# A change to a kernel

A Trainium2 kernel in raw Bass. Each change is traced through the code before it is run; then its result is given, and at the end why.

## The inputs

The reference program's inputs, by name, type and shape:

~~~text
x: float32 [12500, 32]
src: int32 [200000]
dst: int32 [200000]
edge_attr_3: float32 [200000, 3]
edge_attr_32: float32 [200000, 32]
edge_attr_4: float32 [200000, 4]
edge_attr_5: float32 [200000, 5]
edge_weight1: float32 [200000, 1]
L1_gnn_W: float32 [6, 8, 8]
L2_gnn_Wq: float32 [32, 32]
L2_gnn_Wk: float32 [32, 32]
L2_gnn_Wv: float32 [32, 32]
L2_gnn_Wo: float32 [32, 32]
L3_gnn_W1: float32 [32, 64]
L3_gnn_b1: float32 [64]
L3_gnn_W2: float32 [64, 256]
L3_gnn_b2: float32 [256]
L3_gnn_si_w0: float32 [8, 8]
L3_gnn_si_w1: float32 [8, 8]
~~~

## The kernel

This version passes the check below. Parts that the changes do not touch are left out, as marked.

~~~python
from contextlib import ExitStack
import numpy as np
import concourse.bass as bass
from concourse import mybir
F32 = mybir.dt.float32
BF16 = mybir.dt.bfloat16
I32 = mybir.dt.int32
ALU = mybir.AluOpType
ACT = mybir.ActivationFunctionType
AX = mybir.AxisListType.X
RMAX = bass.bass_isa.ReduceOp.max
P = 128
# ... lines 13 to 21 stand in the diff
S = NI * U
EP = S * ST
NOWHERE = 30000.0
SHK = 9
HEADS, DH = 4, 8
BIG = 1.0e30
FLOOR = -1.0e29
MLP = 64
# ... lines 30 to 40 left out
def back(here, before, u, skew):
    turn, slot = (here, u - skew) if u >= skew else (before, u - skew + U)
    return None if turn is None else (turn[0], turn[1], slot)
# ... lines 44 to 49 left out
def number(itg, u):
    return itg * U + u
def build(nc, t):
    with ExitStack() as ctx:
        def sb(name, shape, dt=F32):
            return ctx.enter_context(nc.sbuf_tensor(name, shape, dt))
        def sem(name):
            return ctx.enter_context(nc.semaphore(name))
        def table(name, rows, cols):
            return nc.dram_tensor(name, (rows, cols), F32, kind="Internal").ap()
        psum = ctx.enter_context(nc.psum_tensor("psum", [P, 8, 512], F32))
        acc = sb("acc", [P, NACC])
        peak = sb("peak", [P, NACC])
        X = sb("X", [P, NB, D])
        H = sb("H", [P, NB, D])
        Q = sb("Q", [P, NB, D])
        PROD0 = NB * 2 * D
        FEAT0 = PROD0 + 2 * T * SHK * D
# ... lines 68 to 77 stand in the diff
        base = sb("base", [P, S])
        span = sb("span", [P, S])
        start = sb("start", [P, S])
# ... lines 81 to 87 stand in the diff
        rows = sb("rows", [P, U, T, 64])
        sh = sb("sh", [P, U, T, SHK])
        msg = sb("msg", [P, U, T, 64])
        prod = peak[:, PROD0:FEAT0].rearrange("p (a t k) -> p a t k", a=2, t=T)
        w_fold = sb("w_fold", [96, 3, D])
# ... lines 93 to 100 stand in the diff
        w_exp = lent[0:96, CG:CG + EXP].rearrange("r (i o) -> r i o", i=6)
        sel8 = lent[0:8, CG + EXP:CG + EXP + 96]
        w_l1 = lent[0:8, CG + EXP + 96:CG + EXP + 144].rearrange("r (k o) -> r k o", k=6)
# ... lines 104 to 121 stand in the diff
        merge = sb("merge", [64, 2, W])
        w1 = sb("w1", [D, MLP])
# ... lines 124 to 128 left out
        feat = peak[0:D, FEAT0:HIDDEN0].rearrange("p (u e) -> p u e", u=U)
        hidden = peak[0:MLP + 1, HIDDEN0:HIDDEN0 + 2 * ST].rearrange("p (u e) -> p u e", u=2)
        source = peak[:, SRC0:SRC0 + U * T * 48].rearrange("p (u t f) -> p u t f", u=U, t=T)
        src_t = onehot_t[:, 1, 0:T * DH * 3].rearrange("p (t k) -> p t k", t=T)
        red = onehot_t[:, 2, 0:T * 6 * DH].rearrange("p (q o) -> p q o", o=DH)
        vec = onehot_t[:, 3, 0:T * DH * 3].rearrange("p (t o m) -> p t o m", t=T, m=3)
# ... lines 135 to 137 left out
        tab_q = table("tab_q", NACC, D)
# ... lines 139 to 159 left out
        at = sems("at", "qwin_loaded", "turned", "turned_copied", "query_ready", "score_step",
                  "score_ready", "parts_ready", "parts_turned", "parts_copied", "spread_ready",
                  "peak_ready", "peak_back", "diff_ready", "prob_ready", "msg_ready", "merge_step",
                  "merge_in", "mloc_ready", "merge_relu", "merge_exp", "merged",
                  "ht_ready", "ht_copied", "proj_ready", "proj_copied", "q_stored")
        cv = sems("cv", "agg_free", "sh_loaded", "feat_loaded", "hidden_ready", "hidden_relu",
                  "weights_ready", "scaled", "source_step", "prod_step", "msg_ready", "ht_ready", "ht_copied")
# ... lines 167 to 173 left out
        WSTEPS = 3
# ... lines 175 to 181 stand in the diff
            (w1[:, :], t["L3_gnn_W1"]), (b1[:, :], t["L3_gnn_b1"].rearrange("(m a) -> m a", a=1)),
# ... lines 183 to 191 left out
        def _(dve):
            V = nc.vector
            def step(ins):
                node.inc(ins)
            def settle():
                dve.wait_ge(node.sem, node.n)
            def do(ins):
                step(ins)
                settle()
# ... lines 201 to 205 left out
            V.tensor_scalar(base[:, :], base[:, :], -1.0, None, ALU.mult).then_inc(extremes, 1)
            dve.wait_ge(extremes_all, 2)
            do(V.tensor_scalar(base[:, :], base[:, :], -1.0, None, ALU.mult))
# ... lines 209 to 219 stand in the diff
                got = psum[0:r, bank, 0:8 * k].rearrange("r (k o) -> r k o", k=k)
# ... lines 221 to 230 left out
            step(V.tensor_reduce(si_w[:, :], si_mask[:, :, :].rearrange("r i o -> r o i"), AX, ALU.add))
# ... lines 232 to 238 stand in the diff
                return x.unsqueeze(2).to_broadcast([P, NB, D])
# ... lines 240 to 272 left out
            def add_window(p, k, source, credit, bank, itg, it, u):
                g = number(itg, u)
                window = acc[0:k, bass.ds(window_column(it, u), W)]
                dve.wait_ge(p[source], g + 1 + credit)
                dve.wait_ge(p["agg_free"], g + 2)
                V.tensor_tensor(window, window, psum[0:k, bank + u % 2, 0:W],
                                ALU.add).then_inc(p["agg_free"], 1)
# ... lines 280 to 332 left out
            settle()
# ... lines 334 to 340 stand in the diff
                n = blocks_of(c)
# ... lines 342 to 345 left out
            step(V.tensor_tensor(X[:, :, :], X[:, :, :], H[:, :, :], ALU.add))
# ... lines 347 to 367 stand in the diff
                                ).then_inc(at["score_step"], 1)
                dve.wait_ge(at["score_step"], g * 4 + 3)
                V.tensor_copy(part[1], rest[:, :, :]).then_inc(at["score_step"], 1)
                dve.wait_ge(at["score_step"], g * 4 + 4)
                V.tensor_tensor(part[2], rest[:, :, :], part[1], ALU.subtract).then_inc(at["parts_ready"], 1)
            def at_peak(itg, it, u):
                g = number(itg, u)
# ... lines 375 to 388 stand in the diff
                V.tensor_tensor(diff[:, u, :, :].rearrange("p t h -> p (t h)"),
                                score[:, u, :, :].rearrange("p t h -> p (t h)"),
                                psum[:, 6, 0:T * HEADS], ALU.subtract).then_inc(at["diff_ready"], 1)
            def at_message(itg, it, u):
                g = number(itg, u)
# ... lines 394 to 410 stand in the diff
                dve.wait_ge(at["merge_exp"], g + 1)
                dve.wait_ge(at["merged"], g + 1)
                V.tensor_tensor(merge[:, 0, :], sums, mexp[:, 0, :], ALU.mult).then_inc(at["merge_step"], 1)
                dve.wait_ge(at["scattered"], g + 1 + U)
                V.tensor_tensor(merge[:, 1, :], psum[0:64, 7, 0:W], mexp[:, 1, :],
                                ALU.mult).then_inc(at["merge_step"], 1)
                dve.wait_ge(at["merge_step"], g * 3 + 4)
                V.tensor_tensor(sums, merge[:, 0, :], merge[:, 1, :], ALU.add).then_inc(at["merged"], 1)
# ... lines 419 to 434 stand in the diff
            do(V.tensor_scalar(peak[0:D, 0:NP], acc[D:2 * D, 0:NP], 1e-16, None, ALU.max))
# ... lines 436 to 448 left out
            for k, r in (("agg_free", 2), ("msg_ready", U), ("source_step", 1)):
                dve.sem_inc(cv[k], r)
            def cv_source(itg, it, u):
                g = number(itg, u)
                dve.wait_ge(cv["gathered"][u], (itg + 1) * 16 * T)
                dve.wait_ge(cv["sh_loaded"][u], (itg + 1) * 16)
                dve.wait_ge(cv["source_step"], g * 2 + 1)
                V.tensor_tensor(src_t[:, :, :].rearrange("p t (i m) -> p t i m", m=3),
# ... lines 457 to 473 stand in the diff
                    w[:, :, 0:192].rearrange("p t (i o) -> p t i o", o=DH),
                    source[:, u, :, 0:24].unsqueeze(3).to_broadcast([P, T, 24, DH]), ALU.mult)
                for m in range(3):
                    ins = V.tensor_tensor(
                        products[:, :, 192 + 64 * m:256 + 64 * m].rearrange("p t (i o) -> p t i o", o=DH),
# ... lines 479 to 506 stand in the diff
                dve.wait_ge(cv["post_ready"], c + 1)
# ... lines 508 to 513 left out
        def _(sp):
            sp.dma_start(rel[:, :, :].bitcast(I32), t["dst"]).then_inc(loaded_dst, 16)
# ... lines 516 to 522 stand in the diff
                             ).then_inc(p["idx_loaded"][u], 16)
# ... lines 524 to 528 left out
            for k in range(3):
                sp.wait_ge(node.sem, marks[f"prop{k}"])
                sp.dma_start(dram_nodes(tab[k]), flat(H)).then_inc(prop[k]["table_ready"], 16)
                every_supertile(lambda *a: load_idx(prop[k], "scattered", *a))
            sp.wait_ge(node.sem, marks["tp"])
            sp.dma_start(dram_nodes(tab_tp), flat(H)).then_inc(tp["table_ready"], 16)
            def tp_load(itg, it, u):
                load_idx(tp, "prod_ready", itg, it, u)
                sp.dma_start(sh[:, u, :, :], t["sh"][bass.ds(it * U + u, 1)].rearrange("a p t k -> (a p) t k")
# ... lines 538 to 544 stand in the diff
            sp.wait_ge(at["q_stored"], 32)
            with sp.Fori(0, n_sweeps) as w:
                sp.wait_ge(at["window_step"], (w + 1) * WSTEPS)
                sp.nop(nofuse=True)
                with sp.Fori(0, NI) as it:
                    for u in range(U):
                        load_idx(at, "msg_ready", w * NI + it, it, u)
                        col = sp.value_load(off[0:1, bass.ds(it * U + u, 1)], min_val=0, max_val=NP)
                        sp.dma_start(qwin[:, u, :], tab_q[bass.ds(col, W), :]).then_inc(at["qwin_loaded"][u], 16)
            sp.wait_ge(node.sem, marks["cv"])
# ... lines 555 to 562 left out
            sp.wait_ge(node.sem, marks["out"])
            sp.dma_start(dram_nodes(t["out"]), flat(X)).then_inc(stored, 16)
# ... lines 565 to 577 stand in the diff
                with pool.Fori(0, n_sweeps) as w:
                    with pool.Fori(0, NI) as it:
                        for u in range(U):
                            pool.wait_ge(p["idx_loaded"][u], (w * NI + it + 1) * 16)
# ... lines 582 to 587 left out
        @block.scalar
# ... lines 589 to 595 stand in the diff
                    act.nop(nofuse=True)
                    turn((w * NI, 0), None)
# ... lines 598 to 613 stand in the diff
                A.activation(stat[:, 2, :], stat[:, 1, :], ACT.Sqrt).then_inc(dev_ready, 1)
            deviation(0)
            for k in range(3):
                act.sem_inc(prop[k]["onehot_step"], 1)
# ... lines 618 to 623 left out
            act.sem_inc(tp["onehot_step"], 1)
            act.sem_inc(tp["fold_copied"], 2)
            def tp_turn(here, before):
                for u in range(U):
                    if a := back(here, before, u, 0):
                        make_onehot(tp, *a)
                    if a := back(here, before, u, 1):
# ... lines 631 to 633 left out
                        A.activation(fold_in[:, slot % 2, :], psum[0:96, slot % 2, 0:3 * W],
                                     ACT.Copy).then_inc(tp["fold_copied"], 1)
            act_sweeps(tp, tp_turn)
            deviation(2)
            def copy_turned_rows(p):
                for c in range(NQ):
                    act.wait_ge(p["ht_ready"], c + 1)
                    if c >= 2:
                        act.wait_ge(p["proj_ready" if p is at else "post_ready"], c - 1)
# ... lines 643 to 650 stand in the diff
                        g = number(a[0], a[2])
                        act.wait_ge(at["merge_step"], g * 3 + 2)
                        act.wait_ge(at["merged"], g + 1)
                        A.activation(mrelu[:, 0, :], mdiff[:, :], ACT.Relu, scale=-1.0)
                        A.activation(mrelu[:, 1, :], mdiff[:, :], ACT.Relu).then_inc(at["merge_relu"], 1)
# ... lines 656 to 681 stand in the diff
                for u in range(U):
                    if a := back(here, before, u, 0):
# ... lines 684 to 690 stand in the diff
                        act.wait_ge(cv["sh_loaded"][s], (a[0] + 1) * 16)
                        A.activation(source[:, s, :, 8:16], rows[:, s, :, 0:DH], ACT.Copy)
                        for j in range(T):
                            ins = A.activation(source[:, s, j, 16:48], rows[:, s, j, 0:D], ACT.Copy,
                                               scale=sh[:, s, j, 0:1])
                        ins.then_inc(cv["scaled"], 1)
            act.sem_inc(cv["hidden_relu"], 1)
            act.sem_inc(cv["onehot_step"], 1)
# ... lines 699 to 701 left out
        def _(pe):
            M = nc.tensor
            pe.wait_ge(loaded, 16 * len(loads))
            M.matmul(psum[0:96, 0, 0:48], sel8[:, :], w_l1[:, :, :].rearrange("i k o -> i (k o)"),
                     start=True, stop=True)
# ... lines 707 to 713 stand in the diff
                        ins = M.matmul(psum[:, c, j * k:(j + 1) * k], acc[0:k, c * BPC + j:NP:NB],
                                       times, start=True, stop=True)
                    ins.then_inc(p["post_ready"], 1)
            for k in range(3):
                p = prop[k]
                pe.sem_inc(p["scattered"], U)
                def turn(here, before):
                    for u in range(U):
                        if a := back(here, before, u, 0):
                            g = number(a[0], a[2])
                            pe.wait_ge(p["gathered"][u], (a[0] + 1) * 16 * T)
                            pe.wait_ge(p["onehot_step"], 2 * g + 3)
# ... lines 726 to 732 stand in the diff
                rows_of_acc(p, D + 1, ident[0:D + 1, 0:D + 1])
            pe.sem_inc(tp["scattered"], U)
            pe.sem_inc(tp["folded"], 2)
            def tp_turn(here, before):
                for u in range(U):
# ... lines 738 to 745 left out
                    if a := back(here, before, u, 0):
                        g, s = number(a[0], a[2]), a[2]
                        pe.wait_ge(tp["onehot_step"], 2 * g + 3)
                        pe.wait_ge(tp["prod_ready"], g + 1 + U)
                        pe.wait_ge(tp["fold_copied"], g + 1)
                        for c in range(3):
# ... lines 752 to 758 stand in the diff
            rows_of_acc(tp, D, ident[0:D, 0:D])
# ... lines 760 to 778 left out
            pe.sem_inc(at["scattered"], U)
# ... lines 780 to 817 stand in the diff
                        pe.wait_ge(at["diff_ready"], g + 1)
# ... lines 819 to 832 stand in the diff
            pe.wait_ge(node.sem, marks["at_normal"])
            rows_of_acc(at, D, w_o[:, :])
            pe.sem_inc(cv["scattered"], U)
            pe.sem_inc(cv["weights_ready"], 2)
            def cv_turn(here, before):
                for u in range(U):
                    if a := back(here, before, u, 0):
# ... lines 840 to 846 stand in the diff
                        pe.wait_ge(cv["hidden_relu"], g + 2)
                        pe.wait_ge(cv["msg_ready"], g - 1 + U)
# ... lines 849 to 852 left out
                    if a := back(here, before, u, 2):
                        g, s = number(a[0], a[2]), a[2]
                        pe.wait_ge(cv["msg_ready"], g + 1 + U)
# ... lines 856 to 862 stand in the diff
            sweeps(pe, n_sweeps, cv_turn)
# ... lines 864 to 936 left out
def kernel(**inputs):
# ... lines 938 to 948 left out
    arrays = {
# ... lines 950 to 952 left out
        "sh": _np.concatenate([edges("edge_weight1"), edges("edge_attr_3"), edges("edge_attr_5")], axis=-1),
# ... lines 954 to 960 stand in the diff
        arrays[name] = _np.asarray(inputs[name])
    nc = _bacc.Bacc("TRN2", target_bir_lowering=False, num_devices=1)
    t, ins = {}, {}
# ... lines 964 to 970 left out
~~~

## The check

Each version is built for the chip and then run in the instruction-level simulator with its race detector on. The run must end, and the outputs must be finite and agree with the reference within bounds. A version can fail by a data race, a semaphore race, a deadlock, NaN or inf, wrong values, a read of memory that it has not written, or a refusal by the build. The simulator fills memory that was never written with NaN and refuses most reads of bytes that still belong to an earlier tile.

## Change 1, to the kernel above

~~~diff
--- before.py
+++ after.py
@@ -13,9 +13,9 @@
 N, E, D = 12500, 200000, 32
 NB = -(-N // P)
 NP = NB * P
-W = 128
+W = 64
 NACC = NP + W
-T = 4
+T = 3
 ST = T * P
 U = 4
 NI = -(-E // (ST * U))
@@ -68,10 +68,10 @@
         HIDDEN0 = FEAT0 + U * ST
         SRC0 = HIDDEN0 + 2 * ST
         C = peak[:, 0:NB * D].rearrange("p (b f) -> p b f", b=NB)
-        psum16 = psum[:, 0, 0:256].bitcast(BF16)
+        psum16 = psum[:, 3, 0:256].bitcast(BF16)
         kv_rows = peak[:, 0:NB * 2 * D].rearrange("p (b f) -> p b f", b=NB)
         stat = sb("stat", [P, 4, NB])
-        iota = sb("iota", [P, W])
+        iota = sb("iota", [P, P])
         ident = sb("ident", [P, P])
         dst = sb("dst", [P, S, T])
         rel = sb("rel", [P, S, T])
@@ -81,7 +81,7 @@
         off = sb("off", [P, S], I32)
         reach = sb("reach", [P, 2])
         n_sweeps_i = sb("n_sweeps_i", [P, 1], I32)
-        onehot = sb("onehot", [P, U, T, W])
+        onehot = sb("onehot", [P, U, T, 2 * W])
         dist = sb("dist", [P, T * W])
         one = sb("one", [P, 1])
         idx = sb("idx", [P, U, T], I32)
@@ -93,8 +93,8 @@
         w_qkv = sb("w_qkv", [D, 3, D])
         w_o = sb("w_o", [D, D])
         ht = sb("ht", [D, 2, 4 * P])
-        pen = sb("pen", [P, U, ST])
-        onehot_t = sb("onehot_t", [P, U, ST])
+        pen = sb("pen", [2 * W, U, ST])
+        onehot_t = sb("onehot_t", [2 * W, U, ST])
         CG, EXP = 3 * 6 * D, 6 * D
         lent = onehot_t[:, :, :].rearrange("p u e -> p (u e)")
         cg = lent[0:96, 0:CG].rearrange("r (c i o) -> r c i o", c=3, i=6)
@@ -104,18 +104,19 @@
         si_mask = lent[0:D, CG + EXP + 144:CG + EXP + 208].rearrange("r (i o) -> r i o", i=2)
         si_exp = lent[0:D, CG + EXP + 208:CG + EXP + 272].rearrange("r (i o) -> r i o", i=2)
         fold_in = pen[0:96, 0:2, 0:3 * W]
-        qwin = sb("qwin", [P, U, D])
+        qwin = sb("qwin", [W, U, D])
         qk = sb("qk", [P, T, D])
         score = sb("score", [P, U, T, HEADS])
         diff = sb("diff", [P, U, T, HEADS])
-        masked = sb("masked", [P, NB])
+        masked = sb("masked", [P, 2 * P])
         parts = sb("parts", [P, 2, T, 3 * HEADS], BF16)
         rest = sb("rest", [P, T, HEADS])
         parts_t = sb("parts_t", [3 * HEADS, ST], BF16)
-        pick = sb("pick", [3 * HEADS, HEADS, P], BF16)
+        pick = sb("pick", [3 * HEADS, 2, 2 * W], BF16)
         ident16 = sb("ident16", [P, P], BF16)
-        mloc = sb("mloc", [P, 2, HEADS])
-        mrep = sb("mrep", [P, 64])
+        mloc = sb("mloc", [2 * W, 2, 2])
+        mrep = sb("mrep", [2 * W, 2, 64])
+        both = sb("both", [2 * W, W])
         mdiff = sb("mdiff", [64, W])
         mrelu = sb("mrelu", [64, 2, W])
         mexp = sb("mexp", [64, 2, W])
@@ -175,7 +176,7 @@
         loads = [
             (flat(X), dram_nodes(t["x"])),
             (ident[:, :], t["c_ident"]), (cg[:, :, :, :], t["c_cg"]), (sel8[:, :], t["c_sel"]),
-            (si_mask[:, :, :], t["c_si"]), (feat[0:3 * HEADS, 0, :], t["c_pick"]),
+            (si_mask[:, :, :], t["c_si"]), (feat[0:3 * HEADS, 0, 0:4 * W], t["c_pick"]),
             (w_l1[:, :, :], t["L1_gnn_W"].rearrange("k i o -> i k o")),
             (w_qkv[:, 0, :], t["L2_gnn_Wq"]), (w_qkv[:, 1, :], t["L2_gnn_Wk"]),
             (w_qkv[:, 2, :], t["L2_gnn_Wv"]), (w_o[:, :], t["L2_gnn_Wo"]),
@@ -209,11 +210,13 @@
             do(V.tensor_tensor(span[:, :], span[:, :], base[:, :], ALU.subtract))
             do(V.tensor_reduce(reach[:, 0:1], span[:, :], AX, ALU.max))
             dve.wait_ge(iota_ready, 1)
-            do(V.tensor_scalar(masked[:, 0:NB], iota[:, 0:NB], float(W), reach[:, 0:1], ALU.mult, ALU.is_le))
-            do(V.tensor_reduce(reach[:, 1:2], masked[:, 0:NB], AX, ALU.add))
+            do(V.tensor_scalar(masked[:, 0:P], iota[:, :], float(W), reach[:, 0:1], ALU.mult, ALU.is_le))
+            do(V.tensor_scalar(reach[:, 0:1], reach[:, 0:1], -float(P * W), None, ALU.add))
+            do(V.tensor_scalar(masked[:, P:2 * P], iota[:, :], float(W), reach[:, 0:1], ALU.mult, ALU.is_le))
+            do(V.tensor_reduce(reach[:, 1:2], masked[:, :], AX, ALU.add))
             do(V.tensor_copy(n_sweeps_i[:, :], reach[:, 1:2]))
             marks["n_sweeps"] = node.n
-            n_sweeps = dve.value_load(n_sweeps_i[0:1, 0:1], min_val=1, max_val=NB)
+            n_sweeps = dve.value_load(n_sweeps_i[0:1, 0:1], min_val=1, max_val=NP // W)
             dve.wait_ge(loaded, 16 * len(loads))
             dve.wait_ge(spread_w, 1)
             for mix, (w_rows, r, k, bank) in enumerate(((w_exp, 96, 6, 0), (si_exp, D, 2, 1))):
@@ -232,7 +235,9 @@
             step(V.tensor_scalar(alpha_i[:, :], ident[0:D, 0:D], ALPHA, None, ALU.mult))
             step(V.tensor_scalar(w2[:, 0:64], w2[:, 0:64], C110, None, ALU.mult))
             step(V.memset(one[:, :], 1.0))
-            step(V.tensor_copy(pick[:, :, :].rearrange("r h n -> r (h n)"), feat[0:3 * HEADS, 0, :]))
+            step(V.tensor_copy(pick[:, :, :].rearrange("r h n -> r (h n)"), feat[0:3 * HEADS, 0, 0:4 * W]))
+            step(V.tensor_tensor(both[:, :], ident[:, 0:W], ident[:, W:2 * W], ALU.add))
+            step(V.memset(mrep[:, :, :], 0.0))
             step(V.tensor_copy(ident16[:, :], ident[:, :]))
             step(V.memset(rows[:, :, :, D:D + 1], 1.0))
             def bnf(x):
@@ -334,7 +339,7 @@
             dve.wait_ge(tp["table_ready"], 16)
             layernorm(2)
             marks["at_rows"] = node.n
-            step(V.memset(rows[:, 0, 0, 0:D], 0.0))
+            step(V.memset(rows[0:W, 0, 0, 0:D], 0.0))
             settle()
             marks["q_zero"] = node.n
             for c in range(NQ):
@@ -347,21 +352,21 @@
             before_pass(64)
             dve.wait_ge(at["table_ready"], 16)
             do(V.memset(peak[0:64, :], FLOOR))
-            for k, r in (("score_ready", 1), ("peak_ready", 1), ("diff_ready", 1), ("msg_ready", U),
+            for k, r in (("score_ready", 2), ("peak_ready", 1), ("diff_ready", 1), ("msg_ready", U),
                          ("merge_step", 1), ("merge_in", 1), ("merged", 1), ("parts_ready", 2)):
                 dve.sem_inc(at[k], r)
             def at_score(itg, it, u):
                 g = number(itg, u)
                 dve.wait_ge(at["query_ready"], g + 1)
                 dve.wait_ge(at["gathered"][u], (itg + 1) * 16 * T)
-                V.tensor_tensor(qk[:, :, :], psum[:, 5, 0:T * D].rearrange("p (t f) -> p t f", t=T),
+                V.tensor_tensor(qk[:, :, :], psum[:, 4 + u % 2, 0:T * D].rearrange("p (t f) -> p t f", t=T),
                                 rows[:, u, :, 0:D], ALU.mult).then_inc(at["score_step"], 1)
                 dve.wait_ge(at["score_step"], g * 4 + 1)
                 V.tensor_reduce(score[:, u, :, :].rearrange("p t h -> p (t h)"),
                                 qk[:, :, :].rearrange("p t (h d) -> p (t h) d", h=HEADS),
                                 AX, ALU.add).then_inc(at["score_ready"], 1)
                 part = [parts[:, u % 2, :, k * HEADS:(k + 1) * HEADS] for k in range(3)]
-                dve.wait_ge(at["score_ready"], g + 2)
+                dve.wait_ge(at["score_ready"], g + 3)
                 V.tensor_copy(part[0], score[:, u, :, :]).then_inc(at["score_step"], 1)
                 dve.wait_ge(at["score_step"], g * 4 + 2)
                 V.tensor_tensor(rest[:, :, :], score[:, u, :, :], part[0], ALU.subtract
@@ -375,14 +380,17 @@
                 dve.wait_ge(at["spread_ready"], g + 2)
                 dve.wait_ge(at["turned_copied"], g + 2)
                 dve.nop(nofuse=True)
-                for h in range(HEADS):
-                    ins = V.tensor_tensor_reduce(psum[:, 1 + h, :], psum[:, 1 + h, :], pen[:, u, :], 1.0, FLOOR,
-                                                 ALU.add, ALU.max, mloc[:, u % 2, h:h + 1])
+                for k in range(2):
+                    ins = V.tensor_tensor_reduce(psum[:, 1 + k, 0:ST], psum[:, 1 + k, 0:ST], pen[:, u, :], 1.0, FLOOR,
+                                                 ALU.add, ALU.max, mloc[:, u % 2, k:k + 1])
                 ins.then_inc(at["mloc_ready"], 1)
                 dve.wait_ge(at["mloc_ready"], g + 1)
-                V.tensor_copy(mrep[:, :].rearrange("p (r h d) -> p r h d", r=2, h=HEADS),
-                              mloc[:, u % 2, :].unsqueeze(1).unsqueeze(3).to_broadcast([P, 2, HEADS, DH])
-                              ).then_inc(at["peak_ready"], 1)
+                for r in range(2):
+                    half = slice(r * W, (r + 1) * W)
+                    ins = V.tensor_copy(
+                        mrep[half, u % 2, :].rearrange("p (c k r d) -> p c k r d", c=2, k=2, r=2)[:, :, :, r, :],
+                        mloc[half, u % 2, :].unsqueeze(1).unsqueeze(3).to_broadcast([W, 2, 2, DH]))
+                ins.then_inc(at["peak_ready"], 1)
             def at_shift(itg, it, u):
                 g = number(itg, u)
                 dve.wait_ge(at["peak_back"], g + 1)
@@ -394,17 +402,19 @@
                 dve.wait_ge(at["prob_ready"], g + 1)
                 V.tensor_tensor(msg[:, u, :, 0:D], rows[:, u, :, D:2 * D], msg[:, u, :, D:2 * D],
                                 ALU.mult).then_inc(at["msg_ready"], 1)
-            def at_merge_peaks(itg, it, u):
+            def at_merge_diff(itg, it, u):
                 g = number(itg, u)
                 col = window_column(it, u)
-                running = peak[0:64, bass.ds(col, W)]
-                local = psum[0:64, 6, 128:256]
                 dve.wait_ge(at["peak_back"], g + 1)
                 dve.wait_ge(at["merge_in"], g + 1)
-                V.tensor_tensor(mdiff[:, :], running, local, ALU.subtract).then_inc(at["merge_step"], 1)
+                V.tensor_tensor(mdiff[:, :], peak[0:64, bass.ds(col, W)], psum[0:64, 6, W:2 * W],
+                                ALU.subtract).then_inc(at["merge_step"], 1)
+                return col
+            def at_merge_peaks(itg, it, u, col):
+                g = number(itg, u)
+                running = peak[0:64, bass.ds(col, W)]
                 dve.wait_ge(at["merge_step"], g * 3 + 2)
-                V.tensor_tensor(running, running, local, ALU.max).then_inc(at["merge_in"], 1)
-                return col
+                V.tensor_tensor(running, running, psum[0:64, 6, W:2 * W], ALU.max).then_inc(at["merge_in"], 1)
             def at_merge_sums(itg, it, u, col):
                 g = number(itg, u)
                 sums = acc[0:64, bass.ds(col, W)]
@@ -419,16 +429,19 @@
             def at_turn(here, before):
                 for u in range(U):
                     second, third, fourth = (back(here, before, u, k) for k in (2, 3, 4))
-                    if second:
-                        at_score(*second)
                     if fourth:
-                        col = at_merge_peaks(*fourth)
+                        col = at_merge_diff(*fourth)
                     if third:
                         at_peak(*third)
                     if fourth:
+                        at_merge_peaks(*fourth, col)
+                    if second:
+                        at_score(*second)
+                    if third:
+                        at_shift(*third)
+                    if fourth:
                         at_merge_sums(*fourth, col)
                     if third:
-                        at_shift(*third)
                         at_message(*third)
             windowed(at, at_turn)
             dve.wait_ge(at["done"], 1)
@@ -457,17 +470,18 @@
                                 rows[:, u, :, DH:D].rearrange("p t (i m) -> p t i m", m=3),
                                 sh[:, u, :, 1:4].unsqueeze(2).to_broadcast([P, T, DH, 3]),
                                 ALU.mult).then_inc(cv["source_step"], 1)
+            def cv_source_dots(itg, it, u):
+                g = number(itg, u)
                 dve.wait_ge(cv["source_step"], g * 2 + 2)
                 V.tensor_reduce(source[:, u, :, 0:DH], src_t[:, :, :].rearrange("p t (i m) -> p t i m", m=3),
                                 AX, ALU.add).then_inc(cv["source_step"], 1)
-            def cv_message(itg, it, u):
+            products = peak[:, PROD0:PROD0 + T * 384].rearrange("p (t k) -> p t k", t=T)
+            def cv_products(itg, it, u):
                 g = number(itg, u)
                 dve.wait_ge(cv["weights_ready"], g + 3)
                 dve.wait_ge(cv["source_step"], g * 2 + 3)
                 dve.wait_ge(cv["msg_ready"], g + U)
-                w = psum[:, 1 + 2 * (u % 2):3 + 2 * (u % 2), :].rearrange("p a (t k) -> p (a t) k", t=2)
-                products = peak[:, PROD0:PROD0 + T * 384].rearrange(
-                    "p (t k) -> p t k", t=T)
+                w = psum[:, 1 + 2 * (u % 2):3 + 2 * (u % 2), :].rearrange("p a (t k) -> p (a t) k", t=2)[:, 0:T, :]
                 dve.wait_ge(cv["scaled"], g + 1)
                 V.tensor_tensor(
                     products[:, :, 0:192].rearrange("p t (i o) -> p t i o", o=DH),
@@ -479,28 +493,39 @@
                         w[:, :, 192:256].rearrange("p t (i o) -> p t i o", o=DH),
                         source[:, u, :, 24 + m:48:3].unsqueeze(3).to_broadcast([P, T, DH, DH]), ALU.mult)
                 ins.then_inc(cv["prod_step"], 1)
-                dve.wait_ge(cv["prod_step"], g * 3 + 1)
-                V.tensor_reduce(red[:, :, :],
-                                products.rearrange("p t (g i o) -> p (t g) o i", g=6, o=DH),
+            def cv_sums(itg, it, u):
+                dve.wait_ge(cv["prod_step"], number(itg, u) * 3 + 1)
+                V.tensor_reduce(red[:, :, :], products.rearrange("p t (g i o) -> p (t g) o i", g=6, o=DH),
                                 AX, ALU.add).then_inc(cv["prod_step"], 1)
-                dve.wait_ge(cv["prod_step"], g * 3 + 2)
-                r = red[:, :, :].rearrange("p (t g) o -> p t g o", g=6)
-                V.tensor_tensor(vec[:, :, :, :], r[:, :, 1, :].unsqueeze(3).to_broadcast([P, T, DH, 3]),
+            sums = red[:, :, :].rearrange("p (t g) o -> p t g o", g=6)
+            def cv_scale(itg, it, u):
+                dve.wait_ge(cv["prod_step"], number(itg, u) * 3 + 2)
+                V.tensor_tensor(vec[:, :, :, :], sums[:, :, 1, :].unsqueeze(3).to_broadcast([P, T, DH, 3]),
                                 sh[:, u, :, 1:4].unsqueeze(2).to_broadcast([P, T, DH, 3]),
                                 ALU.mult).then_inc(cv["prod_step"], 1)
-                V.tensor_tensor(msg[:, u, :, 0:DH], r[:, :, 0, :], r[:, :, 2, :], ALU.add)
-                dve.wait_ge(cv["prod_step"], g * 3 + 3)
+                V.tensor_tensor(msg[:, u, :, 0:DH], sums[:, :, 0, :], sums[:, :, 2, :], ALU.add)
+            def cv_message(itg, it, u):
+                dve.wait_ge(cv["prod_step"], number(itg, u) * 3 + 3)
                 V.tensor_tensor(msg[:, u, :, DH:D].rearrange("p t (o m) -> p t o m", m=3), vec[:, :, :, :],
-                                r[:, :, 3:6, :].rearrange("p t m o -> p t o m"),
+                                sums[:, :, 3:6, :].rearrange("p t m o -> p t o m"),
                                 ALU.add).then_inc(cv["msg_ready"], 1)
             def cv_turn(here, before):
                 for u in range(U):
-                    if a := back(here, before, u, 0):
-                        cv_source(*a)
-                    if a := back(here, before, u, 1):
-                        cv_message(*a)
-                    if a := back(here, before, u, 2):
-                        add_window(cv, D, "scattered", U, 5, *a)
+                    now, last, second = (back(here, before, u, k) for k in range(3))
+                    if last:
+                        cv_products(*last)
+                    if now:
+                        cv_source(*now)
+                    if last:
+                        cv_sums(*last)
+                    if now:
+                        cv_source_dots(*now)
+                    if last:
+                        cv_scale(*last)
+                    if second:
+                        add_window(cv, D, "scattered", U, 5, *second)
+                    if last:
+                        cv_message(*last)
             windowed(cv, cv_turn)
             for c in range(NQ):
                 n = blocks_of(c)
@@ -516,7 +541,7 @@
             for out_ap, in_ap in loads:
                 sp.dma_start(out_ap, in_ap).then_inc(loaded, 16)
             sp.wait_ge(node.sem, marks["n_sweeps"])
-            n_sweeps = sp.value_load(n_sweeps_i[0:1, 0:1], min_val=1, max_val=NB)
+            n_sweeps = sp.value_load(n_sweeps_i[0:1, 0:1], min_val=1, max_val=NP // W)
             def load_idx(p, slot_free, itg, it, u):
                 sp.wait_ge(p[slot_free], number(itg, u) + 1)
                 sp.dma_start(idx[:, u, :], t["src"][bass.ds(it * U + u, 1)].rearrange("a p t -> (a p) t")
@@ -538,7 +563,7 @@
                              ).then_inc(tp["sh_loaded"][u], 16)
             every_supertile(tp_load)
             sp.wait_ge(node.sem, marks["q_zero"])
-            sp.dma_start(tab_q[NP:NACC, :], rows[:, 0, 0, 0:D]).then_inc(at["q_stored"], 16)
+            sp.dma_start(tab_q[NP:NACC, :], rows[0:W, 0, 0, 0:D]).then_inc(at["q_stored"], 16)
             sp.wait_ge(at["proj_copied"], NQ)
             sp.dma_start(dram_nodes(tab_kv), flat(kv_rows)).then_inc(at["table_ready"], 16)
             sp.dma_start(dram_nodes(tab_q), flat(Q)).then_inc(at["q_stored"], 16)
@@ -565,13 +590,13 @@
             sp.wait_ge(stored, 16)
         @block.gpsimd
         def _(pool):
-            pool.iota(iota[:, :], pattern=[[1, W]], base=0, channel_multiplier=0,
+            pool.iota(iota[:, :], pattern=[[1, P]], base=0, channel_multiplier=0,
                       allow_small_or_imprecise_dtypes=True).then_inc(iota_ready, 1)
             pool.wait_ge(extremes, 1)
             nc.gpsimd.partition_all_reduce(base[:, :], base[:, :], P, RMAX).then_inc(extremes_all, 1)
             nc.gpsimd.partition_all_reduce(span[:, :], span[:, :], P, RMAX).then_inc(extremes_all, 1)
             pool.wait_ge(node.sem, marks["n_sweeps"])
-            n_sweeps = pool.value_load(n_sweeps_i[0:1, 0:1], min_val=1, max_val=NB)
+            n_sweeps = pool.value_load(n_sweeps_i[0:1, 0:1], min_val=1, max_val=NP // W)
             for p, source, width in ((prop[0], tab[0], D), (prop[1], tab[1], D), (prop[2], tab[2], D),
                                      (tp, tab_tp, D), (at, tab_kv, 2 * D), (cv, tab_cv, D)):
                 pool.wait_ge(p["table_ready"], 16)
@@ -589,7 +614,7 @@
         def _(act):
             A = nc.scalar
             act.wait_ge(node.sem, marks["n_sweeps"])
-            n_sweeps = act.value_load(n_sweeps_i[0:1, 0:1], min_val=1, max_val=NB)
+            n_sweeps = act.value_load(n_sweeps_i[0:1, 0:1], min_val=1, max_val=NP // W)
             def act_sweeps(p, turn):
                 with act.Fori(0, n_sweeps) as w:
                     act.wait_ge(p["window_step"], (w + 1) * WSTEPS)
@@ -598,16 +623,21 @@
                     with act.Fori(1, NI) as it:
                         turn((w * NI + it, it), (w * NI + it - 1, it - 1))
                     turn(None, (w * NI + NI - 1, NI - 1))
-            def make_onehot(p, itg, it, u):
+            def make_onehot(p, itg, it, u, copies=1):
                 g = number(itg, u)
                 act.wait_ge(p["scattered"], g + 1)
                 act.wait_ge(p["onehot_step"], 2 * g + 1)
                 for j in range(T):
-                    ins = A.activation(dist[:, j * W:(j + 1) * W], iota[:, :], ACT.Square,
+                    ins = A.activation(dist[:, j * W:(j + 1) * W], iota[:, 0:W], ACT.Square,
                                        bias=rel[:, bass.ds(it * U + u, 1), j])
                 ins.then_inc(p["onehot_step"], 1)
                 act.wait_ge(p["onehot_step"], 2 * g + 2)
-                A.activation(onehot[:, u, :, :].rearrange("p t n -> p (t n)"), dist[:, :], ACT.Relu,
+                if copies == 1:
+                    out, squares = onehot[:, u, :, 0:W], dist[:, :].rearrange("p (t n) -> p t n", t=T)
+                else:
+                    out = onehot[:, u, :, :].rearrange("p t (c n) -> p t c n", c=2)
+                    squares = dist[:, :].rearrange("p (t n) -> p t n", t=T).unsqueeze(2).to_broadcast([P, T, 2, W])
+                A.activation(out, squares, ACT.Relu,
                              bias=one[:, 0:1], scale=-1.0).then_inc(p["onehot_step"], 1)
             def deviation(k):
                 act.wait_ge(var_ready, k + 1)
@@ -643,8 +673,8 @@
                     A.activation(ht[:, c % 2, 0:blocks_of(c) * P], psum[0:D, c % 2, 0:blocks_of(c) * P],
                                  ACT.Copy).then_inc(p["ht_copied"], 1)
             copy_turned_rows(at)
-            for k, r in (("turned_copied", 1), ("parts_copied", 2), ("onehot_step", 1)):
-                act.sem_inc(at[k], r)
+            for k in ("turned_copied", "parts_copied", "onehot_step"):
+                act.sem_inc(at[k], 1)
             def at_turn(here, before):
                 for u in range(U):
                     if a := back(here, before, u, 4):
@@ -656,26 +686,27 @@
                         act.wait_ge(at["merge_relu"], g + 1)
                         A.activation(mexp[:, :, :], mrelu[:, :, :], ACT.Exp, scale=-1.0
                                      ).then_inc(at["merge_exp"], 1)
-                    if a := back(here, before, u, 2):
-                        g = number(a[0], a[2])
-                        act.wait_ge(at["parts_turned"], g + 1)
-                        act.wait_ge(at["spread_ready"], g + 1)
-                        A.activation(parts_t[:, :], psum16[0:3 * HEADS, :],
-                                     ACT.Copy).then_inc(at["parts_copied"], 1)
                     if a := back(here, before, u, 0):
-                        make_onehot(at, *a)
-                        g = number(a[0], a[2])
-                        act.wait_ge(at["turned"], g + 1)
-                        act.wait_ge(at["msg_ready"], g + 1)
-                        A.activation(onehot_t[:, a[2], :], psum[:, 0, :], ACT.Copy)
-                        A.activation(pen[:, a[2], :], psum[:, 0, :], ACT.Copy, bias=-BIG,
-                                     scale=BIG).then_inc(at["turned_copied"], 1)
+                        make_onehot(at, *a, copies=2)
                     if a := back(here, before, u, 3):
                         g = number(a[0], a[2])
                         act.wait_ge(at["diff_ready"], g + 2)
                         A.activation(msg[:, a[2], :, D:2 * D].rearrange("p t (h d) -> p t h d", h=HEADS),
                                      diff[:, a[2], :, :].unsqueeze(3).to_broadcast([P, T, HEADS, DH]),
                                      ACT.Exp).then_inc(at["prob_ready"], 1)
+                    if a := back(here, before, u, 2):
+                        g = number(a[0], a[2])
+                        act.wait_ge(at["parts_turned"], g + 1)
+                        act.wait_ge(at["spread_ready"], g + 1)
+                        A.activation(parts_t[:, :], psum16[0:3 * HEADS, 0:ST],
+                                     ACT.Copy).then_inc(at["parts_copied"], 1)
+                    if a := back(here, before, u, 0):
+                        g = number(a[0], a[2])
+                        act.wait_ge(at["turned"], g + 1)
+                        act.wait_ge(at["msg_ready"], g + 1)
+                        A.activation(onehot_t[:, a[2], :], psum[:, 0, 0:ST], ACT.Copy)
+                        A.activation(pen[:, a[2], :], psum[:, 0, 0:ST], ACT.Copy, bias=-BIG,
+                                     scale=BIG).then_inc(at["turned_copied"], 1)
             act_sweeps(at, at_turn)
             deviation(3)
             def cv_turn(here, before):
@@ -684,7 +715,7 @@
                         g, s = number(a[0], a[2]), a[2]
                         act.wait_ge(cv["hidden_ready"], g + 1)
                         act.wait_ge(cv["weights_ready"], g + 1)
-                        A.activation(hidden[0:MLP, s % 2, :], psum[0:MLP, 0, :], ACT.Relu,
+                        A.activation(hidden[0:MLP, s % 2, :], psum[0:MLP, 0, 0:ST], ACT.Relu,
                                      bias=b1[:, 0:1]).then_inc(cv["hidden_relu"], 1)
                         make_onehot(cv, *a)
                         act.wait_ge(cv["gathered"][s], (a[0] + 1) * 16 * T)
@@ -707,7 +738,7 @@
             M.matmul(psum[0:D, 1, 0:16], sel8[:, 0:D], si[:, :, :].rearrange("i k o -> i (k o)"),
                      start=True, stop=True).then_inc(spread_w, 1)
             pe.wait_ge(node.sem, marks["n_sweeps"])
-            n_sweeps = pe.value_load(n_sweeps_i[0:1, 0:1], min_val=1, max_val=NB)
+            n_sweeps = pe.value_load(n_sweeps_i[0:1, 0:1], min_val=1, max_val=NP // W)
             def rows_of_acc(p, k, times):
                 for c in range(NC):
                     for j in range(BPC):
@@ -726,7 +757,7 @@
                             pe.wait_ge(p["agg_free"], g + 1)
                             for j in range(T):
                                 ins = M.matmul(psum[0:D + 1, u % 2, 0:W], rows[:, u, j, 0:D + 1],
-                                               onehot[:, u, j, :], start=(j == 0), stop=(j == T - 1))
+                                               onehot[:, u, j, 0:W], start=(j == 0), stop=(j == T - 1))
                             ins.then_inc(p["scattered"], 1)
                 sweeps(pe, n_sweeps, turn)
                 pe.wait_ge(p["done"], 1)
@@ -752,7 +783,7 @@
                             for j in range(T):
                                 ins = M.matmul(psum[0:96, s % 2, c * W:(c + 1) * W],
                                                prod[:, s % 2, j, c * 96:(c + 1) * 96],
-                                               onehot[:, s, j, :], start=(j == 0), stop=(j == T - 1))
+                                               onehot[:, s, j, 0:W], start=(j == 0), stop=(j == T - 1))
                         ins.then_inc(tp["scattered"], 1)
             sweeps(pe, n_sweeps, tp_turn)
             pe.wait_ge(tp["done"], 1)
@@ -780,38 +811,24 @@
             pe.sem_inc(at["spread_ready"], 1)
             def at_turn(here, before):
                 for u in range(U):
+                    if a := back(here, before, u, 4):
+                        g, s = number(a[0], a[2]), a[2]
+                        pe.wait_ge(at["msg_ready"], g + 1 + U)
+                        pe.wait_ge(at["merged"], g + 1)
+                        for j in range(T):
+                            ins = M.matmul(psum[0:64, 7, 0:W], msg[:, s, j, :], onehot[:, s, j, 0:W],
+                                           start=(j == 0), stop=(j == T - 1))
+                        ins.then_inc(at["scattered"], 1)
                     if a := back(here, before, u, 1):
                         g, s = number(a[0], a[2]), a[2]
                         pe.wait_ge(at["turned_copied"], g + 2)
                         pe.wait_ge(at["qwin_loaded"][s], (a[0] + 1) * 16)
                         pe.wait_ge(at["score_ready"], g + 1)
                         for j in range(T):
-                            ins = M.matmul(psum[:, 5, j * D:(j + 1) * D], onehot_t[:, s, j * P:(j + 1) * P],
-                                           qwin[:, s, :], start=True, stop=True)
+                            ins = M.matmul(psum[:, 4 + s % 2, j * D:(j + 1) * D],
+                                           onehot_t[0:W, s, j * P:(j + 1) * P], qwin[:, s, :],
+                                           start=True, stop=True)
                         ins.then_inc(at["query_ready"], 1)
-                    if a := back(here, before, u, 2):
-                        g, s = number(a[0], a[2]), a[2]
-                        pe.wait_ge(at["parts_ready"], g + 1 + 2)
-                        for j in range(T):
-                            ins = M.transpose(psum16[0:3 * HEADS, j * P:(j + 1) * P], parts[:, s % 2, j, :],
-                                              ident16[:, :])
-                        ins.then_inc(at["parts_turned"], 1)
-                    if a := back(here, before, u, 4):
-                        g, s = number(a[0], a[2]), a[2]
-                        pe.wait_ge(at["msg_ready"], g + 1 + U)
-                        pe.wait_ge(at["merged"], g + 1)
-                        for j in range(T):
-                            ins = M.matmul(psum[0:64, 7, 0:W], msg[:, s, j, :], onehot[:, s, j, :],
-                                           start=(j == 0), stop=(j == T - 1))
-                        ins.then_inc(at["scattered"], 1)
-                    if a := back(here, before, u, 0):
-                        g, s = number(a[0], a[2]), a[2]
-                        pe.wait_ge(at["onehot_step"], 2 * g + 3)
-                        pe.wait_ge(at["turned_copied"], g + 1)
-                        pe.wait_ge(at["parts_copied"], g + 1)
-                        for j in range(T):
-                            ins = M.transpose(psum[:, 0, j * P:(j + 1) * P], onehot[:, s, j, :], ident[:, :])
-                        ins.then_inc(at["turned"], 1)
                     if a := back(here, before, u, 3):
                         g, s = number(a[0], a[2]), a[2]
                         pe.wait_ge(at["peak_ready"], g + 2)
@@ -819,14 +836,30 @@
                         pe.wait_ge(at["merge_in"], g + 1)
                         for j in range(T):
                             M.matmul(psum[:, 6, j * HEADS:(j + 1) * HEADS], onehot_t[:, s, j * P:(j + 1) * P],
-                                     mloc[:, s % 2, :], start=True, stop=True)
-                        M.transpose(psum[0:64, 6, 128:256], mrep[:, :], ident[:, :]).then_inc(at["peak_back"], 1)
+                                     mrep[:, s % 2, 0:D:DH], start=True, stop=True)
+                        M.matmul(psum[0:64, 6, W:2 * W], mrep[:, s % 2, :], both[:, :],
+                                 start=True, stop=True).then_inc(at["peak_back"], 1)
                     if a := back(here, before, u, 2):
                         g, s = number(a[0], a[2]), a[2]
-                        pe.wait_ge(at["parts_copied"], g + 3)
+                        pe.wait_ge(at["parts_ready"], g + 1 + 2)
+                        pe.wait_ge(at["parts_copied"], g + 1)
+                        for j in range(T):
+                            ins = M.transpose(psum16[0:3 * HEADS, j * P:(j + 1) * P], parts[:, s % 2, j, :],
+                                              ident16[:, :])
+                        ins.then_inc(at["parts_turned"], 1)
+                    if a := back(here, before, u, 0):
+                        g, s = number(a[0], a[2]), a[2]
+                        pe.wait_ge(at["onehot_step"], 2 * g + 3)
+                        pe.wait_ge(at["turned_copied"], g + 1)
+                        for j in range(T):
+                            ins = M.transpose(psum[:, 0, j * P:(j + 1) * P], onehot[:, s, j, :], ident[:, :])
+                        ins.then_inc(at["turned"], 1)
+                    if a := back(here, before, u, 2):
+                        g, s = number(a[0], a[2]), a[2]
+                        pe.wait_ge(at["parts_copied"], g + 2)
                         pe.wait_ge(at["peak_ready"], g + 1)
-                        for h in range(HEADS):
-                            ins = M.matmul(psum[:, 1 + h, :], pick[:, h, :], parts_t[:, :],
+                        for k in range(2):
+                            ins = M.matmul(psum[:, 1 + k, 0:ST], pick[:, k, :], parts_t[:, :],
                                            start=True, stop=True)
                         ins.then_inc(at["spread_ready"], 1)
             sweeps(pe, n_sweeps, at_turn)
@@ -840,7 +873,7 @@
                         g, s = number(a[0], a[2]), a[2]
                         pe.wait_ge(cv["feat_loaded"][s], (a[0] + 1) * 16)
                         pe.wait_ge(cv["hidden_relu"], g + 1)
-                        M.matmul(psum[0:MLP, 0, :], w1[:, :], feat[:, s, :], start=True,
+                        M.matmul(psum[0:MLP, 0, 0:ST], w1[:, :], feat[:, s, :], start=True,
                                  stop=True).then_inc(cv["hidden_ready"], 1)
                     if a := back(here, before, u, 1):
                         g, s = number(a[0], a[2]), a[2]
@@ -856,7 +889,7 @@
                         pe.wait_ge(cv["onehot_step"], 2 * g + 3)
                         pe.wait_ge(cv["agg_free"], g + 1)
                         for j in range(T):
-                            ins = M.matmul(psum[0:D, 5 + s % 2, 0:W], msg[:, s, j, 0:D], onehot[:, s, j, :],
+                            ins = M.matmul(psum[0:D, 5 + s % 2, 0:W], msg[:, s, j, 0:D], onehot[:, s, j, 0:W],
                                            start=(j == 0), stop=(j == T - 1))
                         ins.then_inc(cv["scattered"], 1)
             pe.wait_ge(node.sem, marks["cv"])
@@ -954,7 +987,7 @@
         "attr4": edges("edge_attr_4"),
         "feat": edges("edge_attr_32").transpose(0, 3, 2, 1).reshape(S, D, ST),
         "c_ident": _np.eye(P, dtype=_np.float32),
-        "c_pick": _np.tile(_np.repeat(_np.eye(HEADS, dtype=_np.float32), P, axis=1), (3, 1)),
+        "c_pick": _np.tile(_np.repeat(_np.eye(HEADS, dtype=_np.float32), W, axis=1), (3, 1)),
         "c_cg": cg, "c_si": si, "c_sel": sel,
     }
     for name in _WEIGHTS:
~~~

### Trace

1. Inventory, in the diff's order.
- Constants: W 128→64, T 4→3. So ST=384, NI=131, S=524, NACC=12608.
- psum16 moves from bank 0 to bank 3.
- iota is [P,P], onehot carries 2W columns, pen and onehot_t have 2W partitions, qwin has W.
- masked is 256 wide, pick [12,2,128], mloc [128,2,2], mrep [128,2,64]; `both` is new.
- c_pick load uses 256 columns. The sweep count is taken in two halves, with max 196.
- `both` is built, mrep zeroed, and the q-zero rows shrink to 64.
- score_ready is seeded 2; query banks are 4+u%2; two reductions replace four; mrep is filled by halves.
- merge_peaks is split and the DVE attention turn reordered.
- cv_message is split into four stages and interleaved.
- The q_zero DMA and the iota pattern change. make_onehot gains copies; parts_copied is seeded 1; the ACT turn is reordered.
- PE turn: scatter, query, peak_back, parts turn, onehot turn, spread. cv slices use ST and W.

2. Layout. PROD0=98·64=6272, FEAT0=6272+1728=8000, HIDDEN0=9536, SRC0=10304, end 10880 < 12608. `products` needs 3·384=1152 ≤ 1728. `lent` has 1536 columns and the last use ends at 768+272=1040. fold_in takes 192 of 384. red takes 144, src_t and vec 72 each. base, span, start and off grow 528 bytes each, but onehot, pen and onehot_t each shrink 2048, so no space sum is needed.

3. Sweep count. The first half counts i=0..127 with 64i ≤ reach. Then 8192 is subtracted and the same test covers i=128..255. Each `do` settles, so the in-place reach update is ordered. For reach 12499 the last i is 195, count 196 = 12544/64. Could padding give a larger reach, now capped at 256 rather than 98? The lines that compute span are left out; nothing printed decides it. Supertiles 521..523 are wholly padding; before, 391 was too.

4. Head packing. c_pick row k·4+h has ones in columns 64h..64h+63, so pick[:,k,:] gives head 2k on partitions 0..63 and 2k+1 on 64..127. onehot is duplicated by copies=2, so its transpose yields both copies on 128 partitions, and pen matches. ACT's output and broadcast source are both [P,3,2,64], three free dimensions.

5. mrep. Half r writes columns c·32+k·16+r·8+d, that is, head 2k+r. The other half's columns hold zero from `V.memset(mrep[:, :, :], 0.0)`. `mrep[:, s % 2, 0:D:DH]` picks columns 0, 8, 16, 24; contracting over 128 rows gives each edge its head maximum once. `both` sums row n and row 64+n, so psum[0:64,6,64:128] is the old transposed table. An empty node holds FLOOR, finite, and FLOOR·0 is 0. Bank 6 columns 0..11 and 64..127 are disjoint, and no group accumulates, so the start flag's bank-wide bit clearing costs nothing, as the Trainium skill's PSUM page describes for has_written. Correct values.

6. Bank and buffer reuse for item g.
- Query(g) waits score_ready ≥ g+1. Seed 2 plus score(g−2) gives g+1, and that is the previous user of bank 4+g%2. The DVE's own wait becomes g+3 after its reduce(g): 2+g+1. Consistent.
- psum16: transpose(g) waits parts_copied ≥ g+1; seed 1 plus copy(g−1). Spread waits g+2, copy(g) done. Bank 0 no longer shares it, so the removed parts_copied wait before the onehot turn guards nothing.
- parts_t: ACT waits spread_ready ≥ g+1, spread(g−1) done.
- Banks 1 and 2: spread(g) waits peak_ready ≥ g+1, peak(g−1) done.
- parts slot g%2 and single `rest`: score(g) follows at_peak(g−1), which waited spread_ready ≥ g+1, so transposes and part[2] of g−1 are done. At a sweep's first item, the previous flush ran every stage.
- mrep slot g%2: at_shift(g−1) waited peak_back ≥ g, so PE's reads of g−2 are done. The r=0 copy has no increment of its own; DVE is strict FIFO and the r=1 copy carries it.

7. Merge. merge_diff(g) waits merge_in ≥ g+1 (seed 1), so the running maximum of g−1 has landed. merge_peaks(g) waits merge_step ≥ 3g+2: seed 1, three per item, plus the diff. PE's bank 6 write of item g waits diff_ready ≥ g+1 and merge_in ≥ g+1. mdiff is rewritten only after merge_sums(g−1) waited merge_exp, hence after its Relu. Closed.

8. Could the reorder deadlock? Middle slot G.
- DVE merge_diff(G−4) needs peak_back from slot G−1.
- at_peak(G−3) needs spread from slot G−1; then merge_peaks(G−4).
- at_score(G−2) needs the query of slot G−1.
- PE scatter(G−4) needs message(G−4) and merged(G−5), both slot G−1. Query(G−1) needs ACT's copy of slot G−1.
- peak_back(G−3) needs the at_peak and merge_peaks just named. The parts turn needs at_score, which has no wait on it.
- ACT merges after merge_diff, makes the onehot after scatter, takes Exp after at_shift, copies parts, then copies the onehot transpose.
- PE spread(G−2) last needs that parts copy; merge_sums needs merge_exp and scatter; message needs Exp.
No cycle. Slot 0 skips old stages; ACT's waits there rest on msg_ready seed 4 and scattered seed 4. The last flush skips new items only.

9. cv. source_step: seed 1, source gives 2g+2, dots 2g+3, products waits 2g+3. prod_step: products 3g+1, sums 3g+2, scale 3g+3, each with its wait. products(g) waits msg_ready ≥ g+4, message(g−1), which frees products, red and vec. cv_source(G), between products and sums of G−1, touches src_t in slot 1, and red is in slot 2. weights(G−1) on PE needs ACT's hidden Relu of G−1, from slot G−1, and message(G−3), so products at the head of the turn can start. add_window(G−2) needs scatter(G−2), fed by message(G−2) of slot G−1. The weight matmuls and cv index gates are left out.
`w[...][:, 0:T, :]` merges banks contiguously and takes three 256-column blocks.

10. Remaining places. tab_q rows NP..NACC are 64, matching rows[0:W]. qwin[64,4,32] takes 64 table rows; the query contracts onehot_t[0:W], K=64. feat host reshape (S,D,ST) follows T. psum[0:96,·,0:192] and fold_in agree. The two mrep copies start at the same partition, 0 or 64, on both sides.

11. Weighing. No fault follows from printed lines. The riskiest new access is the double-buffered mrep read by PE, closed by at_shift's `dve.wait_ge(at["peak_back"], g + 1)`. Residual risk lies in unseen lines that may assume four tiles or a bounded reach. The forecast is a pass.

Verdict before the run: it passes the check (chance of passing: 80 in 100).

### Result

The version passed the check.

## Why change 1 passed

A near version was refused by the build:

~~~text
AssertionError: matmul output free dimension mismatch: expected 128 (rhs free dimension), but got 64
  line 732, in build: @block.tensor
  line 896, in _: sweeps(pe, n_sweeps, cv_turn)
  line 46, in sweeps: turn((w * NI, 0), None)
  line 892, in cv_turn: ins = M.matmul(psum[0:D, 5 + s % 2, 0:W], msg[:, s, j, 0:D], onehot[:, s, j, :],
~~~

From that version to this one (the hunks that bear on the fault; 8 others are left out):

~~~diff
--- before.py
+++ after.py
@@ -890,5 +890,5 @@
                         pe.wait_ge(cv["agg_free"], g + 1)
                         for j in range(T):
-                            ins = M.matmul(psum[0:D, 5 + s % 2, 0:W], msg[:, s, j, 0:D], onehot[:, s, j, :],
+                            ins = M.matmul(psum[0:D, 5 + s % 2, 0:W], msg[:, s, j, 0:D], onehot[:, s, j, 0:W],
                                            start=(j == 0), stop=(j == T - 1))
                         ins.then_inc(cv["scattered"], 1)
~~~

This change declares `onehot` as `[P, U, T, 2 * W]`, which is twice the new window and still 128 columns per tile, because attention transposes two copies of the one-hot rows onto 128 partitions. Windows are now only 64 nodes wide. Every scatter matmul writes a window-wide output, so each must cut the two-window buffer to `0:W`. With `:`, the moving operand has 128 columns against a 64-column output.

The near version left exactly that in the `cv` scatter: `onehot[:, s, j, :]` into `psum[0:D, 5 + s % 2, 0:W]`. The build refused it with "expected 128 (rhs free dimension), but got 64". The deciding rule comes from that message: outside DoubleRow mode, output and rhs free sizes must agree. In the passing version the operand is `onehot[:, s, j, 0:W]`, so both are 64. The prop, tp and attention scatters carry the same cut. In the original kernel `:` was right, because W and the last dimension of `onehot` were both 128.

Among the printed TensorE reads, the full width remains only in `M.transpose(psum[:, 0, j * P:(j + 1) * P], onehot[:, s, j, :], ident[:, :])`, where 128 is wanted. For the non-attention passes, `copies=1` writes only `0:W`, which is also all those scatters read.

The refusal came at build time, so the near version's ordering and values were not run. A chip run of the passing version was also not run.

The trace in hindsight. The forecast was right. Steps 4 to 9 decided it: head packing, semaphore counts and the turn order recount correctly, and ordering and values held in the simulator. The nearest risk was barely treated: step 1 says only "cv slices use ST and W", and no later step compares the scatter's 64-column output with its moving operand. Step 10 checks the query's contraction, not the scatter width. Steps 3 and 9 leave the span computation and weight matmuls to left-out lines. The pass settles these for the tested input only, whose reach is not printed.

To carry over. When the window constant shrinks while a shared buffer's last dimension stays wider for one consumer, check each other reader's slice: outside DoubleRow mode, every matmul's moving free size must equal its output's.
